# A change to a kernel

A Trainium2 kernel in raw Bass. Each change is traced through the code before it is run; then its result is given, and at the end why.

## The inputs

From the reference program:

~~~python
kernel_name = 'mk_xattn_ffn_d2_seqx_r8_369f1e'
~~~

The reference program's inputs, by name, type and shape:

~~~text
x: float32 [32, 64, 128]
ctx_1024: float32 [32, 64, 128]
mask_Bx1x1xS2_ff0: float32 [32, 1, 1, 64]
L0_xattn_w_q: float32 [128, 128]
L0_xattn_b_q: float32 [128]
L0_xattn_w_k: float32 [128, 128]
L0_xattn_b_k: float32 [128]
L0_xattn_w_v: float32 [128, 128]
L0_xattn_b_v: float32 [128]
L0_xattn_w_o: float32 [128, 128]
L0_xattn_b_o: float32 [128]
L0_ffn_shared_gate: float32 [128, 352]
L0_ffn_shared_up: float32 [128, 352]
L0_ffn_shared_down: float32 [352, 128]
L0_ffn_routed_gate: float32 [7, 128, 352]
L0_ffn_routed_up: float32 [7, 128, 352]
L0_ffn_routed_down: float32 [7, 352, 128]
L0_ffn_Wr: float32 [128, 7]
L0_ffn_routing_bias: float32 [7]
L1_xattn_tgt_bias: float32 [1, 1, 64, 64]
L1_xattn_src_wq: float32 [128, 128]
L1_xattn_src_bq: float32 [128]
L1_xattn_src_wk: float32 [128, 128]
L1_xattn_src_bk: float32 [128]
L1_xattn_src_wv: float32 [128, 128]
L1_xattn_src_bv: float32 [128]
L1_xattn_src_wo: float32 [128, 128]
L1_xattn_src_bo: float32 [128]
L1_xattn_tgt_wq: float32 [128, 128]
L1_xattn_tgt_bq: float32 [128]
L1_xattn_tgt_wk: float32 [128, 128]
L1_xattn_tgt_bk: float32 [128]
L1_xattn_tgt_wv: float32 [128, 128]
L1_xattn_tgt_bv: float32 [128]
L1_xattn_tgt_wo: float32 [128, 128]
L1_xattn_tgt_bo: float32 [128]
L1_xattn_lstm_w: float32 [384, 512]
L1_xattn_lstm_b: float32 [512]
L1_xattn_ffn_w1: float32 [128, 512]
L1_xattn_ffn_b1: float32 [512]
L1_xattn_ffn_w2: float32 [512, 128]
L1_xattn_ffn_b2: float32 [128]
L1_ffn_wg: float32 [128, 8]
L1_ffn_w1: float32 [8, 128, 512]
L1_ffn_b1: float32 [8, 512]
L1_ffn_w2: float32 [8, 512, 128]
L1_ffn_b2: float32 [8, 128]
~~~

## The kernel

This version passes the check below. Parts that the changes do not touch are left out, as marked.

~~~python
from contextlib import ExitStack
import concourse.bass as bass
import numpy as np
from concourse import mybir
F32 = mybir.dt.float32
U32 = mybir.dt.uint32
I32 = mybir.dt.int32
F32R = mybir.dt.float32r
ALU = mybir.AluOpType
ACT = mybir.ActivationFunctionType
AX = mybir.AxisListType
P = 128
D = 128
B, S = 32, 64
T = B * S
NT = T // P
H, DK = 16, 8
RG = 4
HR = H // RG
NC = H // 2
E0, HID = 8, 352
NR = E0 - 1
CH = [(0, 128), (128, 128), (256, 96)]
E1, DFF = 8, 512
NF = DFF // P
CAP = int(1.25 * T / E1)
SL = [(0, 128), (128, 128), (256, 64)]
NSLOT = E1 * CAP
NOWHERE = 65536.0
QSCALE = float(DK) ** -0.5
EPS = 1e-5
GRP = 4
WARM = 3
BURST = 20
WARM_LSTM = 5
NU0, NU1 = NT, 2 * NT
C_BQ, C_BK, C_BV = [0, 3, 6], [1, 4, 7], [2, 5, 8]
C_BO1, C_BO2 = 9, 10
C_LB, C_F1, C_B1 = 11, 15, 19
N_COLS = C_B1 + E1 * NF
def wait(eng, sem, value):
    if isinstance(value, int) and value <= 0:
        return
    eng.wait_ge(sem, value)
def steps(eng, n, step):
    step(0, 0)
    step(1, 1)
    if n > 4:
        with eng.Fori(1, n // 2 - 1) as g:
            step(2 * g, 0)
            step(2 * g + 1, 1)
    step(n - 2, 0)
    step(n - 1, 1)
def build(nc, io, out):
    with ExitStack() as ctx:
        def sb(name, shape, dt=F32):
            return ctx.enter_context(nc.sbuf_tensor(name, shape, dt))
        def psum(name, shape):
            return ctx.enter_context(nc.psum_tensor(name, shape, F32))
        def sem(name):
            return ctx.enter_context(nc.semaphore(name))
        slots_in = nc.dram_tensor("slots_in", (NSLOT, D), F32, kind="Internal").ap()
        slots_out = nc.dram_tensor("slots_out", (NSLOT, D), F32, kind="Internal").ap()
        X = sb("X", [P, NT, D])
        xnT = sb("xnT", [P, T])
        G = sb("G", [P, S, 4 * B])
        big = G[:, :, :].rearrange("p t g -> p (t g)")
        hT = [big[:, i * 1536:(i + 1) * 1536].rearrange("p (c t) -> p c t", c=3) for i in range(2)]
        sg = [big[:, 3072 + i * 512:3584 + i * 512] for i in range(2)]
        F1T = [big[:, i * 2048:(i + 1) * 2048].rearrange("p (c t) -> p c t", c=4) for i in range(2)]
        XN = big[:, 4096:6144].rearrange("p (i d) -> p i d", i=NT)
        gath = big[:, 6144:8192].rearrange("p (i d) -> p i d", i=NT)
        ra, rbf = (big[:, 6144 + i * 1024:6144 + i * 1024 + NT * NR * NR].rearrange(
            "p (i e j) -> p i e j", i=NT, e=NR) for i in range(2))
        zeros = big[:, 0:NSLOT * D // P]
        warm = sb("warm", [P, 512], mybir.dt.bfloat16)
        xn = [sb(f"xn{i}", [P, D]) for i in range(2)]
        xs = [sb(f"xs{i}", [P, P]) for i in range(2)]
        st = sb("st", [P, NT, 6])
        mean = sb("mean", [P, NT])
        var = sb("var", [P, NT])
        guess = sb("guess", [P, NT], I32)
        rstd = sb("rstd", [P, NT])
        nw = sb("nw", [P, NT])
        kvs = [sb(f"kvs{i}", [P, P]) for i in range(2)]
        qT = [sb(f"qT{i}", [P, P]) for i in range(2)]
        kexp = [sb(f"kexp{i}", [P, HR, P]) for i in range(2)]
# ... lines 88 to 111 left out
        ident = sb("ident", [P, P])
# ... lines 113 to 116 left out
        before = small[:, 0:NR * NR]
        rev = small[:, NR * NR:NR * NR + E1]
        ebase = small[:, NR * NR + E1:]
        lg = sb("lg", [P, NT, 8])
# ... lines 121 to 133 left out
        with ExitStack() as parts_only:
            def part(name, n):
                return parts_only.enter_context(nc.sbuf_tensor(name, [P, n], F32R))
# ... lines 137 to 146 left out
        SC = psum("SC", [P, RG, 512])
        PJ = psum("PJ", [P, 512])
        PT = psum("PT", [P, 2, 512])
        MI = psum("MI", [P, 512])
        TPB = [MI, PJ]
# ... lines 152 to 169 left out
        N_CONST, N_ATTN, N_MOE, N_LATE = 9, 1, 5, 9
        block = ctx.enter_context(nc.Block())
        @block.sync
        def _(sp):
            sp.dma_start(X[:, :, :], io["x"].rearrange("(i p) d -> p i d", p=P)).then_inc(s["x_loaded"], 16)
            for dst, src in ((ident, "ident"), (cols, "cols"), (hm, "hm"), (small, "small"), (rows, "rows"),
                             (rb, "rb"), (tri, "tri"), (wr, "wr"), (wg1, "wg1")):
                sp.dma_start(dst[:].rearrange("p a b -> p (a b)") if len(dst.shape) == 3 else dst[:, :],
                             io[src]).then_inc(s["consts_loaded"], 16)
            sp.dma_start(wat[:, :, :], io["wat"]).then_inc(s["attn_w_loaded"], 16)
            def ctx_tile(i, p):
                sp.dma_start(kvs[p][:, :], io["ctxT"][:, bass.ds(i * P, P)]).then_inc(kv_loaded[p], 16)
            def load0(n, p):
                wait(sp, s["proj_done"], n - 1)
                ctx_tile(n, p)
            load0(0, 0)
            load0(1, 1)
            sp.dma_start(wg[:, :, :], io["wg"]).then_inc(s["moe0_w_loaded"], 16)
            sp.dma_start(wu[:, :, :], io["wu"]).then_inc(s["moe0_w_loaded"], 16)
            for c in range(2):
                sp.dma_start(wd[:, :, c, :], io["wd"][:, c * P:c * P + P, :].rearrange("e p d -> p e d")
                             ).then_inc(s["moe0_w_loaded"], 16)
            sp.dma_start(wd[0:96, :, 2, :], io["wd"][:, 256:352, :].rearrange("e p d -> p e d")
                         ).then_inc(s["moe0_w_loaded"], 16)
            with sp.Fori(1, NU0 // 2) as g:
                load0(2 * g, 0)
                load0(2 * g + 1, 1)
            for dst, src in ((lw[:, :, :], io["lw"]), (f1[:, :], io["f1"]),
                             (f2[:, :, :], io["f2"].rearrange("(c p) d -> p c d", p=P)),
                             (b2r[:, :, :], io["b2r"]),
                             (msk[0:64, :, :], io["msk"][0]), (msk[64:128, :, :], io["msk"][1]),
                             (tb[0:64, :], io["tb"]), (tb[64:128, :], io["tb"]), (ones[:, :], io["ones"])):
                sp.dma_start(dst, src).then_inc(s["late_w_loaded"], 16)
            sp.wait_ge(s["zero_ready"], 1)
            sp.dma_start(slots_in.rearrange("(p r) d -> p (r d)", p=P), zeros).then_inc(s["zero_stored"], 16)
            with sp.Fori(0, NT) as i:
                wait(sp, s["proj_done"], NU0 + 2 * i - 1)
                ctx_tile(i, 0)
            def store_expert(e, p):
                sp.wait_ge(s["y_ready"], e + 1)
                sp.dma_start(slots_out[bass.ds(e * CAP, 256), :].rearrange("(c p) d -> p c d", p=P),
                             yo[p][:, 0:2, :]).then_inc(y_stored[p], 16)
                sp.dma_start(slots_out[bass.ds(e * CAP + 256, 64), :], yo[p][0:64, 2, :]
                             ).then_inc(y_stored[p], 16)
            def load_expert(e, p):
                if not (isinstance(e, int) and e < 2):
                    store_expert(e - 2, p)
                wait(sp, s["e2_done"], e - 1)
                rows_e = slots_in[bass.ds(e * CAP, CAP), :]
                sp.dma_start(w1s[p][:, :], io["e1w1"][bass.ds(e * P, P), :]).then_inc(xin_loaded[p], 16)
                sp.dma_start(w2s[p][:, :, :], io["e1w2"][bass.ds(e * DFF, DFF), :].rearrange(
                    "(c p) d -> p c d", p=P)).then_inc(xin_loaded[p], 16)
                if isinstance(e, int) and e == 0:
                    sp.wait_ge(s["scattered"], 16 * NT)
                sp.dma_start(xin[p][:, 0:2, :], rows_e[0:256, :].rearrange("(c p) d -> p c d", p=P)
                             ).then_inc(xin_loaded[p], 16)
                sp.dma_start(xin[p][0:64, 2, :], rows_e[256:CAP, :]).then_inc(xin_loaded[p], 16)
            steps(sp, E1, load_expert)
            store_expert(E1 - 2, 0)
            store_expert(E1 - 1, 1)
            sp.wait_ge(s["combined"], NT)
            sp.dma_start(out.rearrange("(i p) d -> p i d", p=P), X[:, :, :]).then_inc(s["out_stored"], 16)
            sp.wait_ge(s["out_stored"], 16)
        @block.gpsimd
        def _(pool):
            k = [0]
            def link(ins):
                k[0] += 1
                ins.then_inc(s["prep_step"], 1)
                pool.wait_ge(s["prep_step"], k[0])
# ... lines 240 to 250 left out
            def scaled(ap, factor):
                link(pool.tensor_scalar(ap, ap, factor, None, ALU.mult))
            for a in range(3):
                scaled(cols[:, C_BQ[a]:C_BQ[a] + 1], QSCALE)
            link(pool.tensor_tensor(cols[:, C_BO1:C_BO1 + 1], cols[:, C_BO1:C_BO1 + 1], cols[:, C_BO2:C_BO2 + 1],
                                    ALU.add))
            scaled(cols[:, C_LB:C_LB + 1], 0.5)
            scaled(cols[:, C_LB + 2:C_LB + 4], 0.5)
            pool.sem_inc(s["prep_done"], 1)
            pool.wait_ge(s["ln_xn"], NT)
            pool.tensor_tensor(X[:, :, :], X[:, :, :], rows[:, 0:1, :].broadcast_to([P, NT, D]), ALU.add
                               ).then_inc(s["bo_added"], 1)
            pool.wait_ge(s["bo_added"], 1)
            pool.wait_ge(s["moe0_w_loaded"], 16 * N_MOE)
            def resid(n, p):
                pool.wait_ge(s["xo_ready"], n + 1)
                xt = X[:, bass.ds(n, 1), :].rearrange("p a d -> p (a d)")
                pool.tensor_tensor(xt, xo[p][:, :], xt, ALU.add).then_inc(s["resid_done"], 1)
            def resid2(e, _):
                for u, (w, parts) in enumerate(((wg, wgP), (wu, wuP))):
                    resid(2 * e + u, u)
                    src, hi, lo = w[:, bass.ds(e, 1), :].rearrange("p a k -> p (a k)"), *(
                        part[:, bass.ds(e * HID, HID)] for part in parts)
                    pool.tensor_copy(hi, src).then_inc(s["w_rounded"], 1)
                    pool.wait_ge(s["w_rounded"], 2 * e + u + 1)
                    pool.tensor_tensor(lo, src, hi, ALU.subtract).then_inc(s["w_split"], 1)
            pool.sem_inc(s["resid_done"], 2)
            steps(pool, NU0 // 2, resid2)
            pool.wait_ge(s["ln_evacuated"], 2 * NT)
            pool.tensor_tensor(xP[1][:, :], xnT[:, :], xP[0][:, :], ALU.subtract).then_inc(s["x_split"], 1)
            pool.wait_ge(s["late_w_loaded"], 16 * N_LATE)
            scaled(lw[:, :, 0:P], 0.5)
            scaled(lw[:, :, 2 * P:4 * P], 0.5)
            scaled(lw[:, 2, :], 0.5)
            scaled(f1[:, :], 0.5)
            pool.sem_inc(s["prep_done"], 1)
            pool.wait_ge(s["ln_evacuated"], 3 * NT)
            with pool.Fori(0, NT) as i:
                wait(pool, s["proj_done"], NU0 + 2 * i)
                pool.tensor_copy(kvs[1][:, :], xnT[:, bass.ds(i * P, P)]).then_inc(s["kv_copied"], 1)
            pool.tensor_tensor(X[:, :, :], X[:, :, :], rows[:, 1:2, :].broadcast_to([P, NT, D]), ALU.add
                               ).then_inc(s["b2_added"], 1)
            with pool.Fori(0, S // 2) as g:
                for u in range(2):
                    t = 2 * g + u
                    pool.wait_ge(s["h_ready"], t + 2)
                    pool.tensor_copy(Hall[:, :, bass.ds(t, 1)], h2[u][:, :].unsqueeze(2)).then_inc(s["h_kept"], 1)
            pool.wait_ge(s["f_added"], GRP)
            pool.memset(gath, 0.0).then_inc(s["gath_zero"], 1)
            def keep(i, p):
                wait(pool, s["ln_xn"], 3 * NT + i + 1)
                pool.tensor_copy(XN[:, bass.ds(i, 1), :], xn[p][:, :].unsqueeze(1)).then_inc(s["xn_kept"], 1)
            steps(pool, NT, keep)
            pool.wait_ge(s["slots_ready"], 1)
            pool.wait_ge(s["zero_stored"], 16)
            pool.wait_ge(s["xn_kept"], NT)
            for i in range(NT):
                pool.indirect_dma_start(slots_in, bass.IndirectOffsetOnAxis(ap=slot[:, i:i + 1], axis=0),
                                        XN[:, i, :], None, bounds_check=NSLOT - 1, oob_is_err=False
                                        ).then_inc(s["scattered"], 16)
            pool.wait_ge(s["gath_zero"], 1)
            for u in range(2):
                pool.wait_ge(y_stored[u], 32 * E1 // 2)
            for i in range(NT):
                pool.indirect_dma_start(gath[:, i, :], None, slots_out,
                                        bass.IndirectOffsetOnAxis(ap=slot[:, i:i + 1], axis=0),
                                        bounds_check=NSLOT - 1, oob_is_err=False
                                        ).then_inc(s["gathered"], 16)
        @block.tensor
        def _(pe):
            pe.wait_ge(s["consts_loaded"], 16 * N_CONST)
            def ln_pass(r, w_logits):
                def step(i, p):
                    m = r * NT + i
                    wait(pe, s["ln_xn"], m + 1)
                    wait(pe, s["ln_evacuated"], m - 1)
                    pe.transpose(TPB[p][:, 0:P], xn[p][:, :], ident[:, :]).then_inc(s["ln_transposed"], 1)
                    if w_logits is not None:
                        k = (r // 2) * NT + i
                        wait(pe, s["ln_evacuated"], m + 1)
                        wait(pe, s["logits_copied"], k - 1)
                        pe.matmul(SC[:, p, 0:8], xs[p][:, :], w_logits, start=True, stop=True
                                  ).then_inc(s["logits_done"], 1)
                steps(pe, NT, step)
            def proj(a, n, i, p):
                if a == 0 or a == 1:
                    cnt = (NU0 // 2 + i + 1) if a == 1 else None
                    if a == 1:
                        pe.wait_ge(kv_loaded[0], 16 * cnt)
                    elif isinstance(n, int):
                        pe.wait_ge(kv_loaded[p], 16 * (n // 2 + 1))
                    else:
                        pe.wait_ge(kv_loaded[p], 8 * (n - p) + 16)
                else:
                    pe.wait_ge(s["kv_copied"], i + 1)
                wait(pe, s["v_ready"], n)
                if a == 2:
                    wait(pe, s["g_copied"], i - 1)
                keep_warm(PJ[:, :], WARM)
                xt = xnT[:, bass.ds(i * P, P)]
                pe.matmul(PJ[:, 0:P], wat[:, 4 * a, :], xt, start=True, stop=True)
                pe.matmul(PJ[:, P:2 * P], wat[:, 4 * a + 1, :], kvs[p][:, :], start=True, stop=True)
                for b in range(2):
                    for h in range(2):
                        last = pe.matmul(PJ[64 * h:64 * h + 64, (2 + b) * P:(3 + b) * P],
                                         kvs[p][:, S * b:S * b + S], wat[:, 4 * a + 2, :], start=True, stop=True)
                last.then_inc(s["proj_done"], 1)
            def keep_warm(bank, n):
                for _ in range(n):
                    pe.matmul(bank, warm[:, 0:P], warm[:, :], start=True, stop=True)
            def scores(n, p):
                pe.wait_ge(s["q_ready"], n + 1)
                pe.wait_ge(s["kexp_ready"], n + 1)
                wait(pe, s["soft_done"], n)
                for r in range(RG):
                    for b in range(2):
                        last = pe.matmul(SC[S * b:S * b + S, r, 0:HR * S], qT[p][32 * r:32 * r + 32, S * b:S * b + S],
                                         kexp[p][32 * r:32 * r + 32, :, S * b:S * b + S], start=True, stop=True)
                last.then_inc(s["scores_done"], 1)
            def probs_t(n, p):
                pe.wait_ge(s["exp_done"], n + 1)
                wait(pe, s["pt_copied"], n)
                for c in range(NC):
                    last = pe.transpose(PT[:, c // 4, (c % 4) * P:(c % 4) * P + P],
                                        sc[p][:, 2 * c:2 * c + 2, :], ident[:, :])
                last.then_inc(s["pt_done"], 1)
            def pv(n, p, last_wo):
                pe.wait_ge(s["pt_copied"], n + 1)
                pe.wait_ge(s["v_ready"], n + 1)
                last_wo()
                for c in range(NC):
                    for b in range(2):
                        last = pe.matmul(MI[S * b:S * b + S, 18 * c:18 * c + 18], PTs[p][:, c, S * b:S * b + S],
                                         vblk[p][:, c, b, :, :], start=True, stop=True)
                last.then_inc(s["pv_done"], 1)
            def out_t(n, p):
                pe.wait_ge(s["norm_done"], n + 1)
                pe.transpose(MI[:, 0:P], on[p][:, :, :], ident[:, :]).then_inc(s["ot_done"], 1)
            ln_pass(0, None)
            pe.wait_ge(s["attn_w_loaded"], 16 * N_ATTN)
            pe.wait_ge(s["prep_done"], 1)
            pe.wait_ge(s["ln_evacuated"], NT)
            def known(v, *values):
                return isinstance(v, int) and v in values
            def out0(n, p):
                pe.wait_ge(s["ot_copied"], n + 1)
                pe.matmul(MI[:, 0:P], oT[p][:, :], wat[:, 3, :], start=True, stop=True).then_inc(s["wo_done"], 1)
            def step0(n, p):
                scores(n, p)
                if not known(n, 0, 1):
                    out_t(n - 2, p)
                if not known(n, NU0 - 1):
                    proj(0, n + 1, n + 1, 1 - p)
                if not known(n, 0, 1):
                    out0(n - 2, p)
                if not known(n, 0):
                    pv(n - 1, 1 - p, lambda: wait(pe, s["xo_ready"], n - 1))
                probs_t(n, p)
            proj(0, 0, 0, 0)
            steps(pe, NU0, step0)
            out_t(NU0 - 2, 0)
            out0(NU0 - 2, 0)
            pv(NU0 - 1, 1, lambda: pe.wait_ge(s["xo_ready"], NU0 - 1))
            out_t(NU0 - 1, 1)
            out0(NU0 - 1, 1)
            ln_pass(1, wr[:, :])
            pe.wait_ge(s["ln_evacuated"], 2 * NT)
            pe.wait_ge(s["moe0_w_loaded"], 16 * N_MOE)
            pe.wait_ge(s["logits_copied"], NT)
            pe.wait_ge(s["w_split"], 2 * E0)
            pe.wait_ge(s["x_split"], 1)
            with pe.Fori(0, GRP) as q:
                xq = [part[:, bass.ds(q * 512, 512)] for part in xP]
                def product(bank, parts, e, o, w):
                    pairs = ((0, 0), (0, 1), (1, 0))
                    for j, (a, b) in enumerate(pairs):
                        last = pe.matmul(bank, parts[a][:, e * HID + o:e * HID + o + w], xq[b], start=(j == 0), stop=(j == 2))
                    return last
                def down(e):
                    k = q * E0 + e
                    pe.wait_ge(s["h_done"], 3 * k + 3)
                    pe.wait_ge(s["acc_done"], k + 1)
                    for t in range(4):
                        for c, (_, w) in enumerate(CH):
                            last = pe.matmul(PT[:, e % 2, t * P:t * P + P], hT[e % 2][0:w, c, t * P:t * P + P],
                                             wd[0:w, e, c, :], start=(c == 0), stop=(c == 2))
                    last.then_inc(s["down_done"], 1)
                for e in range(E0):
                    for c, (o, w) in enumerate(CH):
# ... lines 440 to 442 left out
                        product(SC[0:w, a % 2, :], wgP, e, o, w)
                        product(SC[0:w, 2 + a % 2, :], wuP, e, o, w).then_inc(s["gu_done"], 1)
                    if e:
                        down(e - 1)
# ... lines 447 to 449 left out
            def out1(i):
                pe.wait_ge(s["ot_copied"], NU0 + 2 * i + 2)
                pe.matmul(MI[:, 0:P], wat[:, 7, :], oT[0][:, :], start=True, stop=False)
                pe.matmul(MI[:, 0:P], wat[:, 11, :], oT[1][:, :], start=False, stop=True
                          ).then_inc(s["wo_done"], 1)
            def gates(i, n_proj):
                pe.wait_ge(s["ct_ready"], i + 1)
                pe.wait_ge(s["v_ready"], n_proj)
                xt = xnT[:, bass.ds(i * P, P)]
                for g in range(4):
                    pe.matmul(PJ[:, g * P:g * P + P], lw[:, 0, g * P:g * P + P], xt, start=True, stop=False)
                    last = pe.matmul(PJ[:, g * P:g * P + P], lw[:, 1, g * P:g * P + P], cT[:, :],
                                     start=False, stop=True)
                last.then_inc(s["g_done"], 1)
            def step1(i):
                n = NU0 + 2 * i
                scores(n, 0)
                if not known(i, 0):
                    out_t(n - 2, 0)
                if not known(i, 0, 1):
                    gates(i - 2, n + 1)
                proj(2, n + 1, i, 1)
                if not known(i, 0):
                    pv(n - 1, 1, lambda: pe.wait_ge(s["ot_copied"], n - 1))
                probs_t(n, 0)
                scores(n + 1, 1)
                if not known(i, 0):
                    out_t(n - 1, 1)
                if not known(i, NT - 1):
                    proj(1, n + 2, i + 1, 0)
                if not known(i, 0):
                    out1(i - 1)
                pv(n, 0, lambda: wait(pe, s["ct_ready"], i))
                probs_t(n + 1, 1)
            pe.wait_ge(s["ln_evacuated"], 3 * NT)
            keep_warm(PJ[:, :], BURST)
            proj(1, NU0, 0, 0)
            step1(0)
            step1(1)
            with pe.Fori(0, NT - 3) as j:
                step1(j + 2)
            step1(NT - 1)
            out_t(NU0 + NU1 - 2, 0)
            gates(NT - 2, NU0 + NU1)
# ... lines 494 to 497 left out
            gates(NT - 1, NU0 + NU1)
            keep_warm(SC[:, 2, :], BURST)
            pe.wait_ge(s["g_copied"], NT)
            with pe.Fori(0, S // 2) as g:
                for u in range(2):
# ... lines 503 to 507 left out
                    for k in range(4):
                        last = pe.matmul(SC[:, u, k * B:k * B + B], lw[:, 2, k * P:k * P + P], h2[1 - u][:, :],
                                         start=False, stop=(k == 3))
                    last.then_inc(s["gates_done"], 1)
            pe.wait_ge(s["h_kept"], S + 2)
            for q in range(GRP):
                hq = Hall[:, 8 * q:8 * q + 8, :]
                wait(pe, s["relu_done"], 4 * q)
                for c in range(4):
                    pe.matmul(SC[:, c, :], f1[:, c * P:c * P + P], hq, start=True, stop=True
                              ).then_inc(s["f_done"], 1)
                pe.wait_ge(s["relu_done"], 4 * q + 4)
                wait(pe, s["f_added"], q - 1)
                for t in range(4):
                    for c in range(4):
                        last = pe.matmul(PT[:, q % 2, t * P:t * P + P], F1T[q % 2][:, c, t * P:t * P + P],
                                         f2[:, c, :], start=(c == 0), stop=(c == 3))
                last.then_inc(s["f2_done"], 1)
            ln_pass(3, wg1[:, :])
            pe.wait_ge(s["onehot_ready"], 1)
            pe.wait_ge(s["ln_evacuated"], 4 * NT)
            hot = r3[:, :, :].rearrange("p i e -> p (i e)")
            pe.matmul(PJ[:, 0:P], tri[:, :], hot, start=True, stop=True)
            pe.matmul(MI[:, 0:P], ones[:, :], hot, start=True, stop=True).then_inc(s["count_done"], 1)
            def expert_in(e, p):
                pe.wait_ge(xin_loaded[p], 64 * (e // 2 + 1) if isinstance(e, int) else 32 * (e - p) + 64)
                wait(pe, s["xin_copied"], e - 1)
                for c, (o, w) in enumerate(SL):
                    last = pe.transpose(PT[:, p, o:o + w], xin[p][0:w, c, :], ident[0:w, 0:w])
                last.then_inc(s["xin_transposed"], 1)
            def expert_mid(e, p):
                pe.wait_ge(s["xin_copied"], e + 1)
                for c in range(NF):
                    if c % 2 == 0:
                        wait(pe, s["e1_relu_a"], 2 * e - 1 + c // 2)
                    else:
                        wait(pe, s["e1_relu_v"], 2 * e - 1 + c // 2)
                    pe.matmul(SC[:, c, 0:CAP], w1s[p][:, c * P:c * P + P], xsT[p][:, :], start=True, stop=True
                              ).then_inc(s["e1_done"], 1)
            def expert_out(e, p):
                pe.wait_ge(s["e1_relu_a"], 2 * e + 2)
                pe.wait_ge(s["e1_relu_v"], 2 * e + 2)
                wait(pe, s["y_ready"], e - 1)
                for t, (o, w) in enumerate(SL):
                    for c in range(NF):
                        last = pe.matmul(TPB[p][0:w, t * P:t * P + P], hE[p][:, c, o:o + w], w2s[p][:, c, :],
                                         start=(c == 0), stop=(c == NF - 1))
                last.then_inc(s["e2_done"], 1)
            def expert(e, p):
                expert_mid(e, p)
                if not (isinstance(e, int) and e == E1 - 1):
                    expert_in(e + 1, 1 - p)
                expert_out(e, p)
            pe.wait_ge(s["slots_ready"], 1)
            expert_in(0, 0)
            steps(pe, E1, expert)
        @block.scalar
        def _(act):
            act.wait_ge(s["prep_done"], 1)
            def ln_pass(r):
                def step(i, p):
                    m = r * NT + i
                    wait(act, s["ln_transposed"], m + 1)
                    if r in (1, 3):
                        wait(act, s["logits_done"], (r // 2) * NT + i - 1)
                        act.activation(xs[p][:, :], TPB[p][:, 0:P], ACT.Copy)
                    if r == 1:
                        act.activation(xP[0][:, bass.ds(i * P, P)], TPB[p][:, 0:P], ACT.Copy)
                    act.activation(xnT[:, bass.ds(i * P, P)], TPB[p][:, 0:P], ACT.Copy
                                   ).then_inc(s["ln_evacuated"], 1)
                steps(act, NT, step)
            def q_copy(a, n, p):
                act.wait_ge(s["proj_done"], n + 1)
                act.activation(qT[p][:, :], PJ[:, 0:P], ACT.Identity, bias=cols[:, C_BQ[a]:C_BQ[a] + 1],
                               scale=QSCALE).then_inc(s["q_ready"], 1)
            def exp(n, p):
                act.wait_ge(s["soft_done"], n + 1)
                act.activation(sc[p][:, :, :], sc[p][:, :, :], ACT.Exp).then_inc(s["exp_done"], 1)
            def pt_copy(n, p):
                act.wait_ge(s["pt_done"], n + 1)
                for h in range(2):
                    last = act.activation(PTs[p][:, 4 * h:4 * h + 4, :], PT[:, h, :].rearrange("p (c t) -> p c t", c=4),
                                          ACT.Copy)
                last.then_inc(s["pt_copied"], 1)
            def ot_copy(a, n, p):
                act.wait_ge(s["ot_done"], n + 1)
                act.activation(oT[p][:, :], MI[:, 0:P], ACT.Identity, bias=cols[:, C_BV[a]:C_BV[a] + 1]
                               ).then_inc(s["ot_copied"], 1)
            ln_pass(0)
            def known(v, *values):
                return isinstance(v, int) and v in values
            def xo_copy(n, p):
                act.wait_ge(s["wo_done"], n + 1)
                act.wait_ge(s["resid_done"], n + 1)
                act.activation(xo[p][:, :], MI[:, 0:P], ACT.Copy).then_inc(s["xo_ready"], 1)
            def step0(n, p):
                if not known(n, 0, 1):
                    ot_copy(0, n - 2, p)
                if not known(n, NU0 - 1):
                    q_copy(0, n + 1, 1 - p)
                if not known(n, 0, 1):
                    xo_copy(n - 2, p)
                exp(n, p)
                pt_copy(n, p)
# ... lines 612 to 620 left out
            with act.Fori(0, GRP) as q:
                for e in range(E0):
                    for c, (_, w) in enumerate(CH):
                        a = 3 * e + c
                        act.wait_ge(s["gu_done"], q * 3 * E0 + a + 1)
                        act.activation(sg[a % 2][0:w, :], SC[0:w, a % 2, :], ACT.Silu).then_inc(s["silu_done"], 1)
            ln_pass(2)
            def ct_copy(i):
                act.wait_ge(s["wo_done"], NU0 + i + 1)
                wait(act, s["g_done"], i)
                act.activation(cT[:, :], MI[:, 0:P], ACT.Identity, bias=cols[:, C_BO1:C_BO1 + 1]
                               ).then_inc(s["ct_ready"], 1)
            def g_copy(i):
                act.wait_ge(s["g_done"], i + 1)
                src = PJ[:, :].rearrange("p (g b t) -> p g b t", g=4, b=2)
                dst = G[:, :, :].rearrange("p t (g b) -> p g b t", g=4)[:, :, bass.ds(2 * i, 2), :]
                for g in range(4):
                    last = act.activation(dst[:, g, :, :], src[:, g, :, :], ACT.Identity,
                                          bias=cols[:, C_LB + g:C_LB + g + 1])
                last.then_inc(s["g_copied"], 1)
            def step1(i):
                n = NU0 + 2 * i
                if not known(i, 0):
                    ot_copy(1, n - 2, 0)
                if not known(i, 0, 1):
                    g_copy(i - 2)
                q_copy(2, n + 1, 1)
                exp(n, 0)
                pt_copy(n, 0)
                if not known(i, 0):
                    ot_copy(2, n - 1, 1)
                if not known(i, NT - 1):
                    q_copy(1, n + 2, 0)
                if not known(i, 0):
                    ct_copy(i - 1)
                exp(n + 1, 1)
                pt_copy(n + 1, 1)
# ... lines 658 to 686 left out
            def xin_copy(e, p):
                act.wait_ge(s["xin_transposed"], e + 1)
                act.activation(xsT[p][:, :], PT[:, p, 0:CAP], ACT.Copy).then_inc(s["xin_copied"], 1)
            def expert(e, p):
                wait(act, s["e2_done"], e - 1)
                for c in (0, 2):
                    act.wait_ge(s["e1_done"], NF * e + c + 1)
                    act.activation(hE[p][:, c, :], SC[:, c, 0:CAP], ACT.Relu,
                                   bias=cols[:, bass.ds(C_B1 + NF * e + c, 1)]).then_inc(s["e1_relu_a"], 1)
                if not (isinstance(e, int) and e == E1 - 1):
                    xin_copy(e + 1, 1 - p)
# ... lines 698 to 700 left out
        def _(dve):
            dve.wait_ge(s["x_loaded"], 16)
            newton = [0]
            def rsqrt():
                def link(ins):
                    newton[0] += 1
                    ins.then_inc(s["ln_newton"], 1)
                    dve.wait_ge(s["ln_newton"], newton[0])
                link(dve.tensor_tensor(mean[:, :], st[:, :, 1], st[:, :, 4], ALU.add))
                link(dve.tensor_scalar(mean[:, :], mean[:, :], 0.5, None, ALU.mult))
                link(dve.tensor_tensor(nw[:, :], st[:, :, 1], st[:, :, 4], ALU.subtract))
                link(dve.scalar_tensor_tensor(nw[:, :], nw[:, :], 0.25, nw[:, :], ALU.mult, ALU.mult))
                link(dve.tensor_tensor(var[:, :], st[:, :, 2], st[:, :, 5], ALU.add))
                link(dve.scalar_tensor_tensor(var[:, :], var[:, :], 1.0 / D, nw[:, :], ALU.mult, ALU.add))
                link(dve.tensor_scalar(var[:, :], var[:, :], EPS, None, ALU.add))
                link(dve.tensor_scalar(guess[:, :], var[:, :].bitcast(I32), 1, None, ALU.logical_shift_right))
                link(dve.tensor_scalar(rstd[:, :].bitcast(I32), guess[:, :], -1.0, float(0x5F3759DF), ALU.mult, ALU.add))
                for _ in range(3):
                    link(dve.scalar_tensor_tensor(nw[:, :], rstd[:, :], -0.5, rstd[:, :], ALU.mult, ALU.mult))
                    link(dve.tensor_tensor(nw[:, :], nw[:, :], var[:, :], ALU.mult))
                    link(dve.scalar_tensor_tensor(rstd[:, :], nw[:, :], 1.5, rstd[:, :], ALU.add, ALU.mult))
            def ln_pass(r, copy_logits):
                def stats(i, p):
                    dve.bn_stats(st[:, bass.ds(i, 1), :].rearrange("p a d -> p (a d)"),
                                 X[:, bass.ds(i, 1), :].rearrange("p a d -> p (a d)")).then_inc(s["ln_stats"], 1)
                steps(dve, NT, stats)
                dve.wait_ge(s["ln_stats"], (r + 1) * NT)
                rsqrt()
                def step(i, p):
                    m = r * NT + i
                    xt = X[:, bass.ds(i, 1), :].rearrange("p a d -> p (a d)")
                    wait(dve, s["ln_transposed"], m - 1)
                    if r == 3:
                        wait(dve, s["xn_kept"], i - 1)
                    dve.tensor_scalar(xn[p][:, :], xt, mean[:, bass.ds(i, 1)],
                                      rstd[:, bass.ds(i, 1)], ALU.subtract, ALU.mult
                                      ).then_inc(s["ln_xn"], 1)
                    if copy_logits and not (isinstance(i, int) and i == 0):
                        logits(i - 1, 1 - p)
                def logits(i, p):
                    dve.wait_ge(s["logits_done"], (r // 2) * NT + i + 1)
                    dve.tensor_copy(lg[:, bass.ds(i, 1), :].rearrange("p a e -> p (a e)"), SC[:, p, 0:8]
                                    ).then_inc(s["logits_copied"], 1)
                steps(dve, NT, step)
                if copy_logits:
                    logits(NT - 1, 1)
            def front(a, n, p):
                dve.wait_ge(s["q_ready"], n + 1)
                wait(dve, s["scores_done"], n - 1)
                k_in = PJ[:, P:2 * P].unsqueeze(1).broadcast_to([P, HR, P])
                alone = hm[:, :].unsqueeze(2).broadcast_to([P, HR, P])
                dve.scalar_tensor_tensor(kexp[p][:, :, :], k_in, cols[:, C_BK[a]:C_BK[a] + 1], alone, ALU.add, ALU.mult
                ).then_inc(s["kexp_ready"], 1)
                wait(dve, s["pv_done"], n - 1)
                for h in range(2):
                    src = PJ[64 * h:64 * h + 64, 2 * P:4 * P].rearrange("p (b c h d) -> p c b h d", b=2, c=NC, h=2)
                    last = dve.tensor_copy(vblk[p][64 * h:64 * h + 64, :, :, h, 0:DK], src[:, :, :, h, :])
                last.then_inc(s["v_ready"], 1)
            def soft(a, n, p, bias):
                dve.wait_ge(s["scores_done"], n + 1)
                ps = SC[:, :, 0:HR * S].rearrange("p r (j k) -> p r j k", j=HR)
                t = sc[p][:, :, :]
                t4 = t.rearrange("p (r j) k -> p r j k", r=RG)
                wait(dve, s["pt_done"], n - 1)
                if a == 0:
# ... lines 766 to 768 left out
                    dve.tensor_tensor(t4, ps, mx[p][:, :].rearrange("p (r j) -> p r j", r=RG).unsqueeze(3).broadcast_to(
                        [P, RG, HR, S]), ALU.subtract).then_inc(s["soft_done"], 1)
                else:
                    dve.tensor_tensor(t4, ps, bias.broadcast_to([P, H, S]).rearrange("p (r j) k -> p r j k", r=RG), ALU.add
# ... lines 773 to 778 left out
            def norm(n, p):
                dve.wait_ge(s["pv_done"], n + 1)
                o = MI[:, 0:18 * NC].rearrange("p (h d) -> p h d", h=H)
                dve.reciprocal(rs[p][:, :].unsqueeze(2), o[:, :, DK:DK + 1]).then_inc(s["recip_done"], 1)
                dve.wait_ge(s["recip_done"], n + 1)
                wait(dve, s["ot_done"], n - 1)
                dve.tensor_tensor(on[p][:, :, :], o[:, :, 0:DK], rs[p][:, :].unsqueeze(2).broadcast_to([P, H, DK]),
                                  ALU.mult).then_inc(s["norm_done"], 1)
            ln_pass(0, False)
            dve.wait_ge(s["prep_done"], 1)
            front(0, 0, 0)
            def step0(n, p):
                soft(0, n, p, None)
                if not (isinstance(n, int) and n == NU0 - 1):
                    front(0, n + 1, 1 - p)
                if not (isinstance(n, int) and n == 0):
                    norm(n - 1, 1 - p)
            steps(dve, NU0, step0)
            norm(NU0 - 1, 1)
            dve.wait_ge(s["resid_done"], NU0 + 2)
            ln_pass(1, True)
            dve.wait_ge(s["logits_copied"], NT)
            dve.tensor_tensor(r1[:, :, 0:NR], lg[:, :, 0:NR], rb[:, :].unsqueeze(1).broadcast_to([P, NT, NR]),
                              ALU.mult).then_inc(s["route_one"], 1)
            dve.wait_ge(s["route_one"], 1)
            dve.tensor_scalar(r1[:, :, 0:NR], r1[:, :, 0:NR], -88.0, None, ALU.max).then_inc(s["route_step"], 1)
            dve.wait_ge(s["sig_ready"], 1)
            dve.tensor_scalar(r5[:, :, 0:NR], r1[:, :, 0:NR], 1.0, None, ALU.add).then_inc(s["route_one"], 1)
            dve.wait_ge(s["route_one"], 2)
            dve.reciprocal(r2[:, :, 0:NR], r5[:, :, 0:NR]).then_inc(s["route_one"], 1)
            dve.wait_ge(s["route_one"], 3)
            pr = r2[:, :, 0:NR]
            p_j = pr.unsqueeze(2).broadcast_to([P, NT, NR, NR])
            p_e = pr.unsqueeze(3).broadcast_to([P, NT, NR, NR])
            dve.tensor_tensor(ra[:, :, :, :], p_j, p_e, ALU.is_gt)
            dve.tensor_tensor(rbf[:, :, :, :], p_j, p_e, ALU.is_equal).then_inc(s["route_step"], 1)
# ... lines 815 to 835 left out
            with dve.Fori(0, GRP) as q:
                def acc(e):
# ... lines 838 to 844 left out
                    for t in range(4):
                        xt = X[:, bass.ds(4 * q + t, 1), :].rearrange("p a d -> p (a d)")
                        w = r4[:, bass.ds(4 * q + t, 1), e - 1:e].rearrange("p a e -> p (a e)")
                        last = dve.scalar_tensor_tensor(xt, PT[:, e % 2, t * P:t * P + P], w, xt, ALU.mult, ALU.add)
                    last.then_inc(s["acc_done"], 1)
                for e in range(E0):
                    for c, (_, w) in enumerate(CH):
# ... lines 852 to 857 left out
                acc(E0 - 1)
            dve.wait_ge(s["acc_done"], GRP * E0 + 2)
            ln_pass(2, False)
            dve.wait_ge(s["late_w_loaded"], 16 * N_LATE)
            def step1(i, _):
                n = NU0 + 2 * i
                first, final = (isinstance(i, int) and i == k for k in (0, NT - 1))
                soft(1, n, 0, msk[:, bass.ds(i, 1), :])
                front(2, n + 1, 1)
                if not first:
                    norm(n - 1, 1)
                soft(2, n + 1, 1, tb[:, :].unsqueeze(1))
                if not final:
                    front(1, n + 2, 0)
                norm(n, 0)
# ... lines 873 to 878 left out
            with dve.Fori(0, S // 2) as g:
                for u in range(2):
# ... lines 881 to 889 left out
                    dve.wait_ge(s["h_kept"], t + 1)
                    dve.scalar_tensor_tensor(h2[u][:, :], th[u][:, 3, :], 1.0, tc[u][:, :], ALU.add, ALU.mult
                                             ).then_inc(s["h_ready"], 1)
            dve.wait_ge(s["b2_added"], 1)
            for q in range(GRP):
                dve.wait_ge(s["f2_done"], q + 1)
                x4 = X[:, 4 * q:4 * q + 4, :].rearrange("p a d -> p (a d)")
                dve.tensor_tensor(x4, PT[:, q % 2, :], x4, ALU.add).then_inc(s["f_added"], 1)
            dve.wait_ge(s["f_added"], GRP)
            ln_pass(3, True)
            k = [0]
            def link(ins):
                k[0] += 1
                ins.then_inc(s["gate_step"], 1)
                dve.wait_ge(s["gate_step"], k[0])
            def wide(v):
                return v[:, :].unsqueeze(2).broadcast_to([P, NT, E1])
            dve.wait_ge(s["logits_copied"], 2 * NT)
            link(dve.tensor_reduce(v1[:, :], lg[:, :, :], AX.X, ALU.max))
            link(dve.tensor_tensor(r1[:, :, :], lg[:, :, :], wide(v1), ALU.subtract))
            dve.wait_ge(s["gexp_ready"], 1)
            link(dve.tensor_reduce(v2[:, :], r1[:, :, :], AX.X, ALU.add))
            link(dve.reciprocal(v3[:, :], v2[:, :]))
            link(dve.tensor_tensor(r2[:, :, :], r1[:, :, :], wide(v3), ALU.mult))
            link(dve.tensor_reduce(v1[:, :], r2[:, :, :], AX.X, ALU.max))
            link(dve.tensor_tensor(r4[:, :, :], r2[:, :, :], wide(v1), ALU.is_ge))
            link(dve.tensor_tensor(r4[:, :, :], r4[:, :, :], rev.unsqueeze(1).broadcast_to([P, NT, E1]), ALU.mult))
            link(dve.tensor_reduce(v2[:, :], r4[:, :, :], AX.X, ALU.max))
            dve.tensor_tensor(r3[:, :, :], r4[:, :, :], wide(v2), ALU.is_equal).then_inc(s["onehot_ready"], 1)
# ... lines 919 to 939 left out
            def expert(e, p):
# ... lines 941 to 945 left out
                dve.wait_ge(s["e2_done"], e + 1)
                wait(dve, y_stored[p], 32 * (e // 2) if isinstance(e, int) else 16 * (e - p))
                bias = b2r[:, bass.ds(e, 1), :]
                dve.tensor_tensor(yo[p][:, 0:2, :], TPB[p][:, 0:2 * P].rearrange("p (c d) -> p c d", c=2),
# ... lines 950 to 957 left out
def kernel(**inputs):
# ... lines 959 to 1003 left out
    for name, arr in io.items():
        arr = _np.ascontiguousarray(arr)
        arrays[f"in_{name}"] = arr
        aps[name] = nc.dram_tensor(f"in_{name}", arr.shape, _mybir.dt.from_np(arr.dtype), kind="ExternalInput").ap()
    out = nc.dram_tensor("out_dram", (T, D), F32, kind="ExternalOutput").ap()
# ... lines 1009 to 1012 left out
~~~

## The check

Each version is built for the chip and then run in the instruction-level simulator with its race detector on. The run must end, and the outputs must be finite and agree with the reference within bounds. A version can fail by a data race, a semaphore race, a deadlock, NaN or inf, wrong values, a read of memory that it has not written, or a refusal by the build. The simulator fills memory that was never written with NaN and refuses most reads of bytes that still belong to an earlier tile. The race detector takes semaphore waits and drains, with what follows from them, as order. Queue order serves between TensorE's matmuls and transposes, except in the row-tile case below; on another engine it does not order a compute instruction's write after an earlier compute instruction's read, whatever the distance. It also counts as data races, when nothing orders them, two engines on one PSUM bank and 32-partition quadrant, reads included; two matmuls from different row tiles of one tiling mode into one bank and quadrant; and two Pool instructions in which different Q7 cores both read or both write the same 16 partitions, the cores being counted from each operand's start partition. A wait on an engine's compute instruction covers its earlier compute instructions. Most reads of SBUF or PSUM bytes last written under another tensor's name are refused, padding included.

## Change 1, to the kernel above

~~~diff
--- before.py
+++ after.py
@@ -29,7 +29,7 @@
 NOWHERE = 65536.0
 QSCALE = float(DK) ** -0.5
 EPS = 1e-5
-GRP = 4
+GRP = T // 512
 WARM = 3
 BURST = 20
 WARM_LSTM = 5
@@ -74,8 +74,7 @@
             "p (i e j) -> p i e j", i=NT, e=NR) for i in range(2))
         zeros = big[:, 0:NSLOT * D // P]
         warm = sb("warm", [P, 512], mybir.dt.bfloat16)
-        xn = [sb(f"xn{i}", [P, D]) for i in range(2)]
-        xs = [sb(f"xs{i}", [P, P]) for i in range(2)]
+        xn = [sb("xn0", [P, 4, D]), big[:, 2560:3072].rearrange("p (t d) -> p t d", t=4)]
         st = sb("st", [P, NT, 6])
         mean = sb("mean", [P, NT])
         var = sb("var", [P, NT])
@@ -257,7 +256,7 @@
             scaled(cols[:, C_LB:C_LB + 1], 0.5)
             scaled(cols[:, C_LB + 2:C_LB + 4], 0.5)
             pool.sem_inc(s["prep_done"], 1)
-            pool.wait_ge(s["ln_xn"], NT)
+            pool.wait_ge(s["ln_xn"], GRP)
             pool.tensor_tensor(X[:, :, :], X[:, :, :], rows[:, 0:1, :].broadcast_to([P, NT, D]), ALU.add
                                ).then_inc(s["bo_added"], 1)
             pool.wait_ge(s["bo_added"], 1)
@@ -276,15 +275,17 @@
                     pool.tensor_tensor(lo, src, hi, ALU.subtract).then_inc(s["w_split"], 1)
             pool.sem_inc(s["resid_done"], 2)
             steps(pool, NU0 // 2, resid2)
-            pool.wait_ge(s["ln_evacuated"], 2 * NT)
-            pool.tensor_tensor(xP[1][:, :], xnT[:, :], xP[0][:, :], ALU.subtract).then_inc(s["x_split"], 1)
+            for q in range(GRP):
+                pool.wait_ge(s["ln_evacuated"], GRP + q + 1)
+                pool.tensor_tensor(*(a[:, q * 512:q * 512 + 512] for a in (xP[1], xnT, xP[0])), ALU.subtract
+                                   ).then_inc(s["x_split"], 1)
             pool.wait_ge(s["late_w_loaded"], 16 * N_LATE)
             scaled(lw[:, :, 0:P], 0.5)
             scaled(lw[:, :, 2 * P:4 * P], 0.5)
             scaled(lw[:, 2, :], 0.5)
             scaled(f1[:, :], 0.5)
             pool.sem_inc(s["prep_done"], 1)
-            pool.wait_ge(s["ln_evacuated"], 3 * NT)
+            pool.wait_ge(s["ln_evacuated"], 3 * GRP)
             with pool.Fori(0, NT) as i:
                 wait(pool, s["proj_done"], NU0 + 2 * i)
                 pool.tensor_copy(kvs[1][:, :], xnT[:, bass.ds(i * P, P)]).then_inc(s["kv_copied"], 1)
@@ -297,13 +298,12 @@
                     pool.tensor_copy(Hall[:, :, bass.ds(t, 1)], h2[u][:, :].unsqueeze(2)).then_inc(s["h_kept"], 1)
             pool.wait_ge(s["f_added"], GRP)
             pool.memset(gath, 0.0).then_inc(s["gath_zero"], 1)
-            def keep(i, p):
-                wait(pool, s["ln_xn"], 3 * NT + i + 1)
-                pool.tensor_copy(XN[:, bass.ds(i, 1), :], xn[p][:, :].unsqueeze(1)).then_inc(s["xn_kept"], 1)
-            steps(pool, NT, keep)
+            for q in range(GRP):
+                pool.wait_ge(s["ln_xn"], 3 * GRP + q + 1)
+                pool.tensor_copy(XN[:, 4 * q:4 * q + 4, :], xn[q % 2][:, :, :]).then_inc(s["xn_kept"], 1)
             pool.wait_ge(s["slots_ready"], 1)
             pool.wait_ge(s["zero_stored"], 16)
-            pool.wait_ge(s["xn_kept"], NT)
+            pool.wait_ge(s["xn_kept"], GRP)
             for i in range(NT):
                 pool.indirect_dma_start(slots_in, bass.IndirectOffsetOnAxis(ap=slot[:, i:i + 1], axis=0),
                                         XN[:, i, :], None, bounds_check=NSLOT - 1, oob_is_err=False
@@ -320,18 +320,24 @@
         def _(pe):
             pe.wait_ge(s["consts_loaded"], 16 * N_CONST)
             def ln_pass(r, w_logits):
-                def step(i, p):
-                    m = r * NT + i
-                    wait(pe, s["ln_xn"], m + 1)
-                    wait(pe, s["ln_evacuated"], m - 1)
-                    pe.transpose(TPB[p][:, 0:P], xn[p][:, :], ident[:, :]).then_inc(s["ln_transposed"], 1)
-                    if w_logits is not None:
-                        k = (r // 2) * NT + i
-                        wait(pe, s["ln_evacuated"], m + 1)
-                        wait(pe, s["logits_copied"], k - 1)
-                        pe.matmul(SC[:, p, 0:8], xs[p][:, :], w_logits, start=True, stop=True
-                                  ).then_inc(s["logits_done"], 1)
-                steps(pe, NT, step)
+                def logits(q):
+                    pe.wait_ge(s["ln_evacuated"], r * GRP + q + 1)
+                    wait(pe, s["logits_copied"], (r // 2) * GRP + q - 1)
+                    for t in range(4):
+                        i = 4 * q + t
+                        last = pe.matmul(SC[:, q % 2, 8 * t:8 * t + 8], xnT[:, i * P:i * P + P], w_logits,
+                                         start=True, stop=True)
+                    last.then_inc(s["logits_done"], 1)
+                for q in range(GRP):
+                    pe.wait_ge(s["ln_xn"], r * GRP + q + 1)
+                    wait(pe, s["ln_evacuated"], r * GRP + q - 1)
+                    for t in range(4):
+                        last = pe.transpose(TPB[q % 2][:, t * P:t * P + P], xn[q % 2][:, t, :], ident[:, :])
+                    last.then_inc(s["ln_transposed"], 1)
+                    if w_logits is not None and q:
+                        logits(q - 1)
+                if w_logits is not None:
+                    logits(GRP - 1)
             def proj(a, n, i, p):
                 if a == 0 or a == 1:
                     cnt = (NU0 // 2 + i + 1) if a == 1 else None
@@ -389,7 +395,7 @@
             ln_pass(0, None)
             pe.wait_ge(s["attn_w_loaded"], 16 * N_ATTN)
             pe.wait_ge(s["prep_done"], 1)
-            pe.wait_ge(s["ln_evacuated"], NT)
+            pe.wait_ge(s["ln_evacuated"], GRP)
             def known(v, *values):
                 return isinstance(v, int) and v in values
             def out0(n, p):
@@ -414,11 +420,11 @@
             out_t(NU0 - 1, 1)
             out0(NU0 - 1, 1)
             ln_pass(1, wr[:, :])
-            pe.wait_ge(s["ln_evacuated"], 2 * NT)
+            pe.wait_ge(s["ln_evacuated"], 2 * GRP)
             pe.wait_ge(s["moe0_w_loaded"], 16 * N_MOE)
-            pe.wait_ge(s["logits_copied"], NT)
+            pe.wait_ge(s["logits_copied"], GRP)
             pe.wait_ge(s["w_split"], 2 * E0)
-            pe.wait_ge(s["x_split"], 1)
+            pe.wait_ge(s["x_split"], GRP)
             with pe.Fori(0, GRP) as q:
                 xq = [part[:, bass.ds(q * 512, 512)] for part in xP]
                 def product(bank, parts, e, o, w):
@@ -481,7 +487,7 @@
                     out1(i - 1)
                 pv(n, 0, lambda: wait(pe, s["ct_ready"], i))
                 probs_t(n + 1, 1)
-            pe.wait_ge(s["ln_evacuated"], 3 * NT)
+            pe.wait_ge(s["ln_evacuated"], 3 * GRP)
             keep_warm(PJ[:, :], BURST)
             proj(1, NU0, 0, 0)
             step1(0)
@@ -525,7 +531,7 @@
                 last.then_inc(s["f2_done"], 1)
             ln_pass(3, wg1[:, :])
             pe.wait_ge(s["onehot_ready"], 1)
-            pe.wait_ge(s["ln_evacuated"], 4 * NT)
+            pe.wait_ge(s["ln_evacuated"], 4 * GRP)
             hot = r3[:, :, :].rearrange("p i e -> p (i e)")
             pe.matmul(PJ[:, 0:P], tri[:, :], hot, start=True, stop=True)
             pe.matmul(MI[:, 0:P], ones[:, :], hot, start=True, stop=True).then_inc(s["count_done"], 1)
@@ -565,17 +571,12 @@
         def _(act):
             act.wait_ge(s["prep_done"], 1)
             def ln_pass(r):
-                def step(i, p):
-                    m = r * NT + i
-                    wait(act, s["ln_transposed"], m + 1)
-                    if r in (1, 3):
-                        wait(act, s["logits_done"], (r // 2) * NT + i - 1)
-                        act.activation(xs[p][:, :], TPB[p][:, 0:P], ACT.Copy)
+                for q in range(GRP):
+                    act.wait_ge(s["ln_transposed"], r * GRP + q + 1)
                     if r == 1:
-                        act.activation(xP[0][:, bass.ds(i * P, P)], TPB[p][:, 0:P], ACT.Copy)
-                    act.activation(xnT[:, bass.ds(i * P, P)], TPB[p][:, 0:P], ACT.Copy
+                        act.activation(xP[0][:, q * 512:q * 512 + 512], TPB[q % 2][:, :], ACT.Copy)
+                    act.activation(xnT[:, q * 512:q * 512 + 512], TPB[q % 2][:, :], ACT.Copy
                                    ).then_inc(s["ln_evacuated"], 1)
-                steps(act, NT, step)
             def q_copy(a, n, p):
                 act.wait_ge(s["proj_done"], n + 1)
                 act.activation(qT[p][:, :], PJ[:, 0:P], ACT.Identity, bias=cols[:, C_BQ[a]:C_BQ[a] + 1],
@@ -726,24 +727,25 @@
                 steps(dve, NT, stats)
                 dve.wait_ge(s["ln_stats"], (r + 1) * NT)
                 rsqrt()
-                def step(i, p):
-                    m = r * NT + i
-                    xt = X[:, bass.ds(i, 1), :].rearrange("p a d -> p (a d)")
-                    wait(dve, s["ln_transposed"], m - 1)
+                def logits(q):
+                    dve.wait_ge(s["logits_done"], (r // 2) * GRP + q + 1)
+                    dve.tensor_copy(lg[:, 4 * q:4 * q + 4, :],
+                                    SC[:, q % 2, 0:32].rearrange("p (i e) -> p i e", i=4)
+                                    ).then_inc(s["logits_copied"], 1)
+                for q in range(GRP):
+                    wait(dve, s["ln_transposed"], r * GRP + q - 1)
                     if r == 3:
-                        wait(dve, s["xn_kept"], i - 1)
-                    dve.tensor_scalar(xn[p][:, :], xt, mean[:, bass.ds(i, 1)],
-                                      rstd[:, bass.ds(i, 1)], ALU.subtract, ALU.mult
-                                      ).then_inc(s["ln_xn"], 1)
-                    if copy_logits and not (isinstance(i, int) and i == 0):
-                        logits(i - 1, 1 - p)
-                def logits(i, p):
-                    dve.wait_ge(s["logits_done"], (r // 2) * NT + i + 1)
-                    dve.tensor_copy(lg[:, bass.ds(i, 1), :].rearrange("p a e -> p (a e)"), SC[:, p, 0:8]
-                                    ).then_inc(s["logits_copied"], 1)
-                steps(dve, NT, step)
+                        wait(dve, s["xn_kept"], q - 1)
+                    for t in range(4):
+                        i = 4 * q + t
+                        last = dve.tensor_scalar(xn[q % 2][:, t, :], X[:, i, :], mean[:, i:i + 1], rstd[:, i:i + 1],
+                                                 ALU.subtract, ALU.mult)
+                    last.then_inc(s["ln_xn"], 1)
+                    if copy_logits and q > 1:
+                        logits(q - 2)
                 if copy_logits:
-                    logits(NT - 1, 1)
+                    logits(GRP - 2)
+                    logits(GRP - 1)
             def front(a, n, p):
                 dve.wait_ge(s["q_ready"], n + 1)
                 wait(dve, s["scores_done"], n - 1)
@@ -797,7 +799,7 @@
             norm(NU0 - 1, 1)
             dve.wait_ge(s["resid_done"], NU0 + 2)
             ln_pass(1, True)
-            dve.wait_ge(s["logits_copied"], NT)
+            dve.wait_ge(s["logits_copied"], GRP)
             dve.tensor_tensor(r1[:, :, 0:NR], lg[:, :, 0:NR], rb[:, :].unsqueeze(1).broadcast_to([P, NT, NR]),
                               ALU.mult).then_inc(s["route_one"], 1)
             dve.wait_ge(s["route_one"], 1)
@@ -904,7 +906,7 @@
                 dve.wait_ge(s["gate_step"], k[0])
             def wide(v):
                 return v[:, :].unsqueeze(2).broadcast_to([P, NT, E1])
-            dve.wait_ge(s["logits_copied"], 2 * NT)
+            dve.wait_ge(s["logits_copied"], 2 * GRP)
             link(dve.tensor_reduce(v1[:, :], lg[:, :, :], AX.X, ALU.max))
             link(dve.tensor_tensor(r1[:, :, :], lg[:, :, :], wide(v1), ALU.subtract))
             dve.wait_ge(s["gexp_ready"], 1)
~~~

### Trace

1. The hunks, in order.
- `GRP = T // 512`: a constant, 2048 // 512 = 4.
- `xn`, `xs`: `xs` goes; `xn[0]` becomes [P, 4, D]; `xn[1]` becomes columns 2560 to 3071 of `G`.
- Pool `bo_added`: the wait on `ln_xn` goes from NT to GRP.
- Pool `x_split`: four subtractions of 512 columns instead of one; the pass 2 wait becomes 3 * GRP.
- Pool keep: four copies of four tiles; `xn_kept` counts to GRP.
- PE `ln_pass`: four transposes per increment into `TPB[q % 2]`; logits read `xnT` and write 32 columns of SC bank q % 2.
- PE waits on `ln_evacuated`, `logits_copied`, `x_split` rescaled to GRP.
- ACT `ln_pass`: one 512-wide evacuation per q; the `xs` copy and its `logits_done` wait go.
- DVE `ln_pass`: four `tensor_scalar` per increment, logits lagging by two; later waits rescaled.

2. Space and shapes. Old: two `xn` of 512 B and two `xs` of 512 B per partition, 2048 B. New: `xn0` is 4 * 128 * 4 = 2048 B. The total is unchanged. `TPB[q % 2][:, :]` is 512 fp32, exactly one bank. `xn[q % 2][:, t, :]` is [128, 128] in both forms, and the logits' stationary `xnT[:, i * P:i * P + P]` is F32 as `xs` was. Pool touches only SBUF here: `xP[1]`, `xnT`, `xP[0]`, and `XN` from `xn`.

3. Does `xn[1]` collide with another view of `G`? Extents: `hT[0]` 0–1535, `hT[1]` 1536–3071, `sg` 3072–4095, `F1T[0]` 0–2047, `F1T[1]` 2048–4095, `XN` 4096–6143, `gath`, `ra`, `rbf` from 6144. `zeros` is 2560 * 128 / 128 = 2560 columns, 0–2559, and ends where `xn[1]` begins. The overlaps are `hT[1]`, `F1T[1]` and `G` itself at t = 20 to 23. All are the same tensor name.

4. Pass 1 into `hT[1]`. The DVE writes `hT[1]` in the MoE (that line is left out) from the gate product, which exists only after `gu_done`. PE issues those matmuls after its pass 1 transposes, and matmuls complete in program order, as the Trainium skill's TensorE page states. The product is also behind `pe.wait_ge(s["logits_copied"], GRP)`. The reads of `xn[1]` are therefore over.

5. `hT[1]` into pass 2. The last reader is `down(7)` of q = 3. The DVE runs `dve.wait_ge(s["acc_done"], GRP * E0 + 2)` before `ln_pass(2, False)`. The last `acc` reads PT, which `down(7)` fills; its wait is in left-out lines, but it consumes that result. The DVE's own `hT[1]` writes lie before that completion too.

6. Pass 2 into `G`. The first `g_copy` is in `step1(2)` and waits `g_done`, which PE raises after all pass 2 transposes. The DVE's writes precede those through `ln_xn`. Ordered.

7. LSTM and FFN into pass 3. Is `F1T[1]` still read when the DVE writes `xn[1]`? `f2_done` = 4 is raised by the last matmul reading `F1T[1]`, and the DVE waits `f2_done` for each q, then `f_added` = GRP, before `ln_pass(3, True)`. The relu writers come before through `relu_done`, and the LSTM reads of `G` are earlier on PE. Nothing of 2560–3071 is live after that except `xn[1]`.

8. `xn` reuse counts. DVE waits `r * GRP + q - 1` on `ln_transposed`. Pass 0: q = 0 and 1 do not wait, q = 2 waits 1, q = 3 waits 2. Pass 1, q = 0 waits 3, which is pass 0's q = 2, the last user of `xn[0]`; q = 1 waits 4. Pass 3, q = 1 waits 12. In pass 3 Pool also reads: q = 2 waits `xn_kept` 1, q = 3 waits 2, matching Pool copies 0 and 1. The increment sits on the last of four `tensor_scalar`; a wait on it covers the three before, and the ScalarE and VectorE queues are strict FIFO in the Trainium skill's PSUM page.

9. Transpose banks. PE waits `r * GRP + q - 1` on `ln_evacuated`: q = 2 waits for q = 0's evacuation from MI, q = 3 for q = 1's from PJ. Pass 1, q = 0 writes MI after `ln_xn` 5, behind `resid_done` NU0 + 2 = 18, hence after Pool's last `resid`, after `xo_ready`, after ACT's last read of MI. PJ's last attention readers are earlier in that chain. Pass 3: `ln_xn` 13 stands behind the whole LSTM. `count_done` writes PJ and MI after `ln_evacuated` 4 * GRP = 16.

10. Four matmuls with `start=True` in one SC bank: each start clears the bank's bits, not its data. Each group is one matmul that overwrites, on disjoint columns 8t to 8t + 7, so the Trainium skill's PSUM page gives no lost partial sum here. The same holds for the transposes.

11. Logits handshake, pass 1. DVE q = 0, 1 give `ln_xn` 5, 6; PE transposes both, then `logits(0)` needs `ln_evacuated` 5. DVE q = 2 needs `ln_transposed` 5, then `logits(0)` waits `logits_done` 1. PE q = 2, then `logits(1)`, needs no copy. DVE q = 3 needs `ln_transposed` 6, then copies 1. PE q = 3, `logits(2)` waits `logits_copied` 1, `logits(3)` waits 2; DVE copies 2, then 3. Pass 3 adds 4: PE waits 3, 4, 5, 6 and DVE 5 to 8. No cycle. Bank q % 2 is rewritten only after copy q - 2.

12. The removed ACT wait guarded `xs`. Is `xnT` overwritten before the logits read it? The next writer is the following pass, which waits a later `ln_transposed` from PE. Pool's reads of `xnT` and `xP[0]` wait `GRP + q + 1`, raised by the second ACT copy after the `xP[0]` copy. Pass 2's ACT writes come after PE passed `x_split` GRP; pass 3's come after `b2_added`, hence after Pool's `kv_copied` reads.

13. Pool's `bo_added` writes X after `ln_xn` 4, which covers all sixteen reads. `mean` and `rstd` are rewritten in later passes after waits that follow from `ln_xn` through PE. In pass 3 Pool reaches its keep copies after `f_added` and the `gath` memset, with no need of `xn_kept` first, so DVE q = 2 can go on.

14. Left-out lines (PE's pass 2 call, ACT's pass 1 and 3 calls, parts of `acc`, `expert`, `soft`, `kernel`) may use these semaphores; nothing printed shows an old count remaining. The riskiest access is the DVE's pass 3 write of `xn[1]` over `F1T[1]`, closed by `dve.wait_ge(s["f2_done"], q + 1)`; next is pass 2 over `hT[1]`, closed by the `acc_done` wait. No fault was found, so the forecast is that the version passes.

Verdict before the run: it passes the check (chance of passing: 86 in 100).

### Result

The version passed the check.

## Why change 1 passed

A near version was refused by the build:

~~~text
AssertionError: ran out of SBUF while allocating tensor wuP1 (dt.float32r[128, 2816]); need 11264B, have 10400B (base=218944, top=229344)
  line 1011, in kernel: build(nc, aps, out)
  line 138, in build: wuP = [part(f"wuP{i}", E0 * HID) for i in range(2)]
  line 135, in part: return parts_only.enter_context(nc.sbuf_tensor(name, [P, n], F32R))
~~~

From that version to this one:

~~~diff
--- before.py
+++ after.py
@@ -75,5 +75,5 @@
         zeros = big[:, 0:NSLOT * D // P]
         warm = sb("warm", [P, 512], mybir.dt.bfloat16)
-        xn = [sb(f"xn{i}", [P, 4, D]) for i in range(2)]
+        xn = [sb("xn0", [P, 4, D]), big[:, 2560:3072].rearrange("p (t d) -> p t d", t=4)]
         st = sb("st", [P, NT, 6])
         mean = sb("mean", [P, NT])
~~~

The easiest break was space. The passing kernel held two `xn` and two `xs` of 512 B per partition, 2048 B in all. Widening to `[P, 4, D]` costs 4 * 128 * 4 = 2048 B for each half. The near version allocated both halves, 4096 B, and the build refused `wuP1`: it needs 11264 B and has 10400 B, 864 B short. The only differing line is `xn = [sb("xn0", [P, 4, D]), big[:, 2560:3072].rearrange("p (t d) -> p t d", t=4)]`. It gives 2048 B back, so by arithmetic 12448 B would stand before `wuP1`, 1184 B more than it needs. The message shows that a named tensor from `sbuf_tensor` needs its own bytes while it is open; that a view of `G` takes none is read from the code and agrees with the pass.

The view must then be dead space during each layer-norm pass. Columns 2560 to 3071 start where `zeros` ends, and lie in `hT[1]` (1536–3071) and `F1T[1]` (2048–4095). The code orders both: `dve.wait_ge(s["acc_done"], GRP * E0 + 2)` before pass 2, and `dve.wait_ge(s["f2_done"], q + 1)` before pass 3. Removing either wait is not run.

On a chip. No chip run of this version is shown, and a pass in the simulator leaves that open.

The trace in hindsight. Step 2 decided the build: 2048 B before and after, exactly the amount by which the near version is larger. Steps 3 to 7 decided the reuse of `G`, with extents that recount correctly. Steps 8 and 11 recount as well: pass 3 waits `logits_copied` 3, 4, 5, 6. Step 5 leaned on the left-out start of `acc`, and step 14 on left-out lines that might have kept old counts; the simulator pass settles both for the checker.

To carry over. When a change widens a staging buffer and moves half of it into a view of a larger tensor, total the bytes against the buffers removed, then list every other view over those columns and find the wait that ends its last use before each new write.
